# A change to a kernel

A Trainium2 kernel in raw Bass. Each change is traced through the code before it is run; then its result is given, and at the end why.

## The inputs

From the reference program:

~~~python
kernel_name = 'mk_flamingo_gated_d1_seqx_r4_e39b7e'
~~~

The reference program's inputs, by name, type and shape:

~~~text
x: float32 [8, 512, 256]
ctx_1024: float32 [8, 1601, 256]
g_xattn: float32 [1]
g_ffn: float32 [1]
L0_xattn_Wq: float32 [256, 256]
L0_xattn_Wk: float32 [256, 256]
L0_xattn_Wv: float32 [256, 256]
L0_xattn_Wo: float32 [256, 256]
L0_ffn_router_w: float32 [8, 256]
L0_ffn_w1: float32 [8, 256, 1024]
L0_ffn_w2: float32 [8, 1024, 256]
~~~

## The kernel

This version passes the check below. Parts that the changes do not touch are left out, as marked.

~~~python
from contextlib import ExitStack
import numpy as np
import concourse.bass as bass
from concourse import mybir
ALU = mybir.AluOpType
ACT = mybir.ActivationFunctionType
AX = mybir.AxisListType
F32 = mybir.dt.float32
BF16 = mybir.dt.bfloat16
I32 = mybir.dt.int32
U32 = mybir.dt.uint32
SP_ENGINE = mybir.EngineType.SP
DVE_ENGINE = mybir.EngineType.DVE
P = 128
B, N, D = 8, 512, 256
L = 1601
H = 16
DH = D // H
E, HID = 8, 1024
EPS = 1e-5
# ... lines 21 to 41 stand in the diff
PAD_ROWS = N + BLK
REGION = TOKENS + BLK
SPARE = E * REGION
NBLK = (2 * TOKENS) // BLK + E - 1
HC = HID // P
LOADS = 16 * 2 * BLOCKS
FILL_AT = {
    1: ("next", "k", 0), 3: ("next", "k", 1), 4: ("tail", "o_turn", 3), 5: ("tail", "attn_turn", 1),
    7: ("tail", "out_proj", 0), 9: ("tail", "out_proj", 1), 11: ("next", "k", 2), 13: ("next", "k", 3),
    15: ("next", "k", 4), 16: ("cur", "o_turn", 0), 18: ("next", "k", 5), 19: ("tail", "row_turn", 0),
    20: ("tail", "row_turn", 1), 22: ("tail", "logits", 0), 24: ("next", "k", 6), 26: ("next", "k", 7),
# ... lines 53 to 71 stand in the diff
EARLY_SPLIT = [piece for piece in EARLY if piece[0] in ("k", "q")]
EARLY_COPIED = [piece for piece in EARLY if piece[0] not in ("k", "q")]
BANKS_EARLY = 8
# ... lines 75 to 83 left out
class Iteration:
    def __init__(self, b, tail=True, cur=True, nxt=True):
        self.b, self.tail, self.cur, self.next = b, tail, cur, nxt
# ... lines 87 to 90 left out
        self.number = {(name, i): n for n, (_, name, i) in enumerate(order)}
# ... lines 92 to 95 left out
    def fill(self, s):
        if s not in self.table:
            return None
        kind, name, i = self.table[s]
# ... lines 100 to 109 stand in the diff
        c = i if name == "q" else KC + i
        return c, ORDER.index(c), columns(name, i)
    def made(self, name, i):
        return self.base + self.number[(name, i)] + 1
# ... lines 114 to 120 left out
def wait(eng, sem, value):
    if not (isinstance(value, int) and value <= 0):
        eng.wait_ge(sem, value)
def wait_apart(eng, sem, value, passed):
    eng.wait_ge(sem, value)
    eng.sem_inc(passed, 1)
class Chain:
    def __init__(self, eng, sem, before):
        self.eng, self.sem, self.n, self.any = eng, sem, before, False
    def __call__(self, ins):
        self.n, self.any = self.n + 1, True
        ins.then_inc(self.sem, 1)
    def settle(self):
        if self.any:
            self.eng.wait_ge(self.sem, self.n)
# ... lines 136 to 143 stand in the diff
    w1_all, w2_all, pads_in, expert_in = (keep[name] for name in ("w1_all", "w2_all", "pads_in", "expert_in"))
    x_rows = x.rearrange("b (t p) c -> b p t c", p=P)
    out_rows = out[0:TOKENS, :].rearrange("(b t p) c -> b p t c", p=P, t=NT)
    ctx_rows = ctx_t.rearrange("b (k p) l -> b p k l", p=P)
    def sb(name, shape, dt=F32):
        return ctx.enter_context(nc.sbuf_tensor(name, shape, dt))
    def sem(name):
        return ctx.enter_context(nc.semaphore(name))
    def under(weights, at, shape, dt=F32):
        n = int(np.prod(shape)) * (2 if dt == BF16 else 4) // 4
        names = " ".join("abcdef"[0:len(shape)])
# ... lines 155 to 173 stand in the diff
    x2 = sb("x2", [P, NT, D])
    routed_rows = sb("routed_rows", [P, 2, NT, ROW])
    parts = sb("parts", [P, 2, 3, N], BF16)
    resid = sb("resid", [P, 2, N])
    o_acc = sb("o_acc", [P, N])
    row_t = sb("row_t", [P, KC, N])
    projections = sb("projections", [P, 4, KC, D])
    wq_sb, wk_sb, wv_sb, wo_sb = (projections[:, i, :, :] for i in range(4))
# ... lines 182 to 184 left out
    tgx = sb("tgx", [P, 1])
    tgf = sb("tgf", [P, 1])
    negmax = sb("negmax", [P, 4, 2])
    z = sb("z", [P, RING, GH])
    rz = sb("rz", [P, RING, GH])
# ... lines 190 to 196 left out
    minus_half = sb("minus_half", [P, NT])
# ... lines 198 to 212 left out
    blocks_i = sb("blocks_i", [P, E], I32)
    blocks_of = sb("blocks_of", [P, E])
    ones_e = sb("ones_e", [P, E])
# ... lines 216 to 225 stand in the diff
    half_cols = [slice(half * N // 2, (half + 1) * N // 2) for half in range(2)]
    scores = ctx.enter_context(nc.psum_tensor("scores", [P, 2 * SLOTS, N], F32))
    acc = ctx.enter_context(nc.psum_tensor("acc", [P, N], F32))
    spare = ctx.enter_context(nc.psum_tensor("spare", [P, N], F32))
# ... lines 230 to 236 left out
    stack_in = [sem(f"stack_in_{g}") for g in range(G)]
    x_loaded = sem("x_loaded")
    ctx_loaded = sem("ctx_loaded")
    x2_loaded = sem("x2_loaded")
    scores_ready = sem("scores_ready")
    negmax_ready = sem("negmax_ready")
# ... lines 243 to 248 stand in the diff
    fill_taken = sem("fill_taken")
    early_ctx = [sem(f"early_ctx_{c}") for c in range(KCHUNK)]
    early_k_in = [sem(f"early_k_in_{half}") for half in range(2)]
    early_q_in = sem("early_q_in")
# ... lines 253 to 255 left out
    early_stored = [sem(f"early_stored_{at}") for at in range(CHUNKS)]
# ... lines 257 to 296 left out
    keep.update(room=room, projections=projections, q_stack=q_stack, parts=parts, row_t=row_t, scores=scores, spare=spare,
                plan_step=plan_step, rows_out=rows_out, x2_stored=x2_stored, last_placed=last_placed)
    passed_sp, passed_dve, passed_pool = (sem(f"passed_{e}") for e in ("sp", "dve", "pool"))
# ... lines 300 to 304 left out
    def load_w2(eng, e):
        eng.dma_start(w2_all[:, e * HC * D:(e + 1) * HC * D].rearrange("p (k c) -> p k c", k=HC),
                      w2[e].rearrange("(k p) c -> p k c", p=P)).then_inc(expert_in[e], 16)
    def load_q_block(eng, arrived, b, g, blk):
# ... lines 309 to 315 stand in the diff
    def stacks_by(b, g):
        return b * LOADS - (LOADS if b > 0 and g == 0 else 0)
    HALFWAY = KCOLS[KCHUNK // 2]
    def store_early(eng, name, i):
        at = EARLY_SPLIT.index((name, i))
        eng.wait_ge(parts_ready, at + 1)
        if name == "q":
            eng.dma_start(q_parts_dram[0, :, i * P:(i + 1) * P, :].rearrange("s p n -> p s n"),
                          early_parts[:, at, :, :]).then_inc(early_stored[at], 16)
        else:
            m, i = i // KCHUNK, i % KCHUNK
            eng.dma_start(k_parts_dram[0, :, m * P:(m + 1) * P, KCOLS[i]:KCOLS[i + 1]].rearrange("s p n -> p s n"),
                          early_parts[:, at, :, 0:KCOLS[i + 1] - KCOLS[i]]).then_inc(early_stored[at], 16)
    def stored_early(eng, *pieces):
        for piece in pieces:
            eng.wait_ge(early_stored[EARLY_SPLIT.index(piece)], 16)
    @block.sync
    def _(sp):
# ... lines 334 to 348 left out
        def load_x(it):
            sp.wait_ge(fill_taken, it.made("x_turn", 1))
            sp.dma_start(x_in[:, :, :], x_rows[it.b + 2]).then_inc(x_loaded, 16)
        def load_ctx(it):
            sp.wait_ge(fill_taken, it.made("v", VF - 1))
            sp.dma_start(ctx_sb[:, :, :], ctx_rows[it.b + 2]).then_inc(ctx_loaded, 16)
        def first():
            sp.dma_start(x_in[:, :, :], x_rows[0]).then_inc(x_loaded, 16)
            for c in range(KCHUNK):
                cols = slice(KCOLS[c], KCOLS[c + 1])
                sp.dma_start(ctx_sb[:, :, cols], ctx_rows[0][:, :, cols]).then_inc(early_ctx[c], 16)
# ... lines 360 to 363 left out
            stored_early(sp, ("k", 0), ("k", 1))
            for blk in range(BLOCKS):
                load_k_block(sp, early_k_in[0], 0, 0, blk, slice(0, HALFWAY))
# ... lines 367 to 373 stand in the diff
            sp.dma_start(x_in[:, :, :], x_rows[1]).then_inc(x_loaded, 16)
        def run(it):
            b = it.b
            if b == 0:
                sp.wait_ge(fill_taken, it.made("own_v", VF - 1))
                sp.dma_start(ctx_sb[:, :, :], ctx_rows[1]).then_inc(ctx_loaded, 16)
# ... lines 380 to 386 stand in the diff
                    wait(sp, stack_in[g], stacks_by(b, g))
                for c in ORDER[0:KCHUNK]:
                    store_parts(it, c)
            if b == 0:
                load_stacks(0, 3)
            if it.tail:
                sp.wait_ge(fill_taken, it.made("out_proj", 1))
                sp.dma_start(out_rows[b - 1], x2[:, :, :]).then_inc(x2_stored, 16)
# ... lines 395 to 397 left out
            if it.cur:
# ... lines 399 to 401 left out
                sp.dma_start(x2[:, :, :], x_rows[b]).then_inc(x2_loaded, 16)
            if it.ahead:
                load_x(it)
            if it.next:
                stores = CHUNKS // 2 * 16
# ... lines 407 to 418 stand in the diff
        def load_w1_behind(group):
            for e in range(E):
                if W1_BEHIND[e] == group:
                    load_w1(sp, e)
        def write_pads():
            sp.dma_start(routed[SPARE:SPARE + BLK, :], pad_row[:, :]).then_inc(pads_in, 16)
            sp.wait_ge(pads_known, 1)
            for e in range(E):
                at = nc.values_load(plan[0:1, e + 2 * NBLK:e + 2 * NBLK + 1], engines=[SP_ENGINE], min_val=0,
                                    max_val=SPARE - PAD_ROWS)
                sp.dma_start(routed[bass.ds(at, PAD_ROWS), :].rearrange("(k p) c -> p k c", p=P),
                             pad_row[:, :].unsqueeze(1).to_broadcast([P, PAD_ROWS // P, ROW])).then_inc(pads_in, 16)
        def last():
            b = B - 1
# ... lines 433 to 439 stand in the diff
            sp.wait_ge(vz_ready, B * STEPS)
            sp.wait_ge(pv_done, B * STEPS)
            for e in range(E):
# ... lines 443 to 445 left out
            sp.dma_start(out_rows[b], x2[:, :, :]).then_inc(x2_stored, 16)
# ... lines 447 to 450 left out
    def _(pe):
# ... lines 452 to 459 left out
        def project_k(bank, i, halves):
            m, c = i // KCHUNK, i % KCHUNK
            for k in halves:
                mm = pe.matmul(bank[:, 0:KCOLS[c + 1] - KCOLS[c]], wk_sb[:, k, m * P:(m + 1) * P],
# ... lines 464 to 474 stand in the diff
                pe.transpose(bank[:, 0:P], ones[:, :], ident[:, :])
        def first():
            pe.wait_ge(constants, 1)
            keep_warm(acc, WARM_TURNS)
            for n, (name, i) in enumerate(EARLY):
# ... lines 480 to 497 left out
                bank = early_bank(n)
# ... lines 499 to 507 left out
        def fill(it, name, i, halves):
# ... lines 509 to 555 left out
            if 1 in halves:
                mm.then_inc(fill_ready, 1)
        def first_logits(it):
            pe.wait_ge(fill_taken, it.made("logits", 0) - 1)
            for t in range(NT // 2):
# ... lines 561 to 597 stand in the diff
                if it.cur:
                    unit_scores(it.b, s, 0)
                for f, halves in it.halves(s):
                    fill(it, *f, halves)
# ... lines 602 to 605 left out
                if s >= 2 and it.cur:
                    weigh(it.b, s - 2)
                if s < 2 and it.tail:
                    weigh(it.b - 1, STEPS + s - 2)
        def last():
# ... lines 611 to 625 stand in the diff
                pe.wait_ge(acc_taken, B * G + half)
                for t in half_tiles[half]:
                    mm = pe.transpose(scores[:, half, t * P:(t + 1) * P], o_acc[:, t * P:(t + 1) * P], ident[:, :])
# ... lines 629 to 669 left out
    def _(act):
        def first():
# ... lines 672 to 677 left out
            for n, (name, i) in enumerate(EARLY):
                act.wait_ge(early_ready, n + 1)
                bank = early_bank(n)
                if name in ("q", "k"):
                    cols = columns(name, i)
                    act.activation(early_parts[:, EARLY_SPLIT.index((name, i)), 0, 0:cols], bank[:, 0:cols], ACT.Copy,
                                   scale=D ** -0.5 if name == "q" else 1.0).then_inc(high_ready, 1)
                elif name == "x_turn":
                    act.copy(x_t[:, i, :], bank[:, :]).then_inc(early_copied, 1)
                else:
                    act.copy(v_ones[0][:, 2 * i:2 * i + 2, :, 0:DH],
                             bank[:, :].rearrange("p (t h c) -> p t h c", t=2, h=H)).then_inc(early_copied, 1)
            act.wait_ge(gates_in, 32)
            act.wait_ge(tanh_ready, 1)
            act.activation(tgx[:, :], gx[:, :], ACT.Tanh).then_inc(tanh_ready, 1)
            act.activation(tgf[:, :], gf[:, :], ACT.Tanh).then_inc(tanh_ready, 1)
        def take(it, name, i):
            b = it.b
            if name in ("q", "k"):
                c, at, n = it.chunk(name, i)
                act.wait_ge(fill_ready, it.made(name, i))
                wait(act, parts_stored[c % 2], (b * (CHUNKS // 2) + at // 2) * 16)
                act.activation(parts[:, c % 2, 0, 0:n], spare[:, 0:n], ACT.Copy,
                               scale=D ** -0.5 if name == "q" else 1.0).then_inc(high_ready, 1)
            elif name in ("v", "own_v"):
# ... lines 703 to 712 stand in the diff
            elif name == "logits":
                act.wait_ge(fill_taken, it.made("logits", 0))
                act.activation(prob[:, 1, :, :], prob[:, 0, :, :], ACT.Exp).then_inc(route_exp, 1)
        def last():
            for half in range(2):
                act.wait_ge(last_attn_turned, half + 1)
                act.copy(attn_t[:, 1, half_cols[half]], scores[:, half, half_cols[half]]).then_inc(last_attn_copied, 1)
            for half, k in ((0, 0), (0, 1), (1, 0)):
                act.wait_ge(last_rows_turned, 2 * half + k + 1)
                act.copy(row_t[:, k, half_cols[half]], scores[:, 2 * half + k, half_cols[half]]).then_inc(last_row_t_by_act, 1)
            act.wait_ge(last_logits_shifted, 1)
            act.activation(prob[:, 1, :, :], prob[:, 0, :, :], ACT.Exp).then_inc(route_exp, 1)
        def run(it):
            b = it.b
            for s in range(STEPS):
                if b == 0 and s < RING:
# ... lines 729 to 751 stand in the diff
        first()
        over_batches(act, run)
# ... lines 754 to 766 stand in the diff
            chain(dve.tensor_reduce(top[:, k, :], values, AX.X, ALU.max))
            yield
            chain(dve.tensor_tensor(tmp[:, 0, :, :], values, bc(top[:, k, :]), ALU.is_equal))
# ... lines 770 to 777 left out
        def first():
# ... lines 779 to 790 left out
            for at, (name, i) in enumerate(EARLY_SPLIT):
                n = EARLY.index((name, i))
                cols = columns(name, i)
# ... lines 794 to 802 left out
        def take(it, name, i):
# ... lines 804 to 808 left out
            elif name in ("q", "k"):
                c, at, n = it.chunk(name, i)
# ... lines 811 to 814 left out
            elif name == "o_turn":
                of = spare[:, :].rearrange("p (t j c) -> p t j c", t=NT, j=GH)
                dve.reciprocal(rden[:, :, :], of[:, :, :, DH]).then_inc(rden_ready, 1)
                dve.wait_ge(rden_ready, b * G + i + 1 if i < G - 1 else b * G)
                dve.tensor_tensor(attn[:, :, i * GH * DH:(i + 1) * GH * DH].rearrange("p t (j c) -> p t j c", j=GH),
                                  of[:, :, :, 0:DH], rden[:, :, :].unsqueeze(3).to_broadcast([P, NT, GH, DH]),
                                  ALU.mult).then_inc(fill_taken, 1)
            elif name == "out_proj":
# ... lines 823 to 826 left out
                dve.scalar_tensor_tensor(out=view, in0=spare[:, :], scalar=tgx[:, 0:1], in1=view,
                                         op0=ALU.mult, op1=ALU.add).then_inc(fill_taken, 1)
            elif name == "logits":
                lg = spare[:, 0:NT * E].rearrange("p (t e) -> p t e", t=NT)
                dve.tensor_reduce(top[:, 7, :], lg, AX.X, ALU.max).then_inc(logits_max, 1)
                dve.wait_ge(logits_max, b)
                dve.tensor_tensor(prob[:, 0, :, :], lg, bc(top[:, 7, :]), ALU.subtract).then_inc(fill_taken, 1)
            elif name == "pads":
# ... lines 835 to 840 stand in the diff
        def route(b, chain):
            dve.wait_ge(route_exp, b)
            chain(dve.tensor_reduce(top[:, 6, :], prob[:, 1, :, :], AX.X, ALU.add))
# ... lines 844 to 872 left out
        def place_rows(it, chain):
            dve.wait_ge(fill_taken, it.made("prefix", 0))
# ... lines 875 to 883 left out
            chain(dve.tensor_copy(routed_rows[:, :, :, D + 1].bitcast(U32),
                                  token[:, :].unsqueeze(1).to_broadcast([P, 2, NT])))
            yield
# ... lines 887 to 918 stand in the diff
                    if p == 1 and it.tail and s in (OUT + 1, OUT + 2):
                        for t in range(2 * (s - OUT - 1), 2 * (s - OUT)):
                            dve.bn_stats(stats2[:, t, :], x2[:, t, :]).then_inc(stats2_done, 1)
# ... lines 922 to 947 left out
        def last():
            b = B - 1
            reciprocals(b, STEPS - 1)
            dve.wait_ge(pv_done, B * STEPS)
            for cols in half_cols:
                dve.tensor_copy(o_acc[:, cols], acc[:, cols]).then_inc(acc_taken, 1)
            for half in range(2):
                turned_o = scores[:, half, :].rearrange("p (t j c) -> p t j c", t=NT, j=GH)
                tiles = slice(2 * half, 2 * half + 2)
                dve.wait_ge(last_o_turned, half + 1)
                dve.reciprocal(rden[:, tiles, :], turned_o[:, tiles, :, DH]).then_inc(rden_ready, 1)
                dve.wait_ge(rden_ready, B * G + half)
                dve.tensor_tensor(attn[:, tiles, (G - 1) * GH * DH:].rearrange("p t (j c) -> p t j c", j=GH),
                                  turned_o[:, tiles, :, 0:DH], rden[:, tiles, :].unsqueeze(3).to_broadcast([P, 2, GH, DH]),
                                  ALU.mult).then_inc(last_attn_ready, 1)
            dve.wait_ge(x2_loaded, B * 16)
# ... lines 964 to 970 stand in the diff
                    dve.bn_stats(stats2[:, t, :], x2[:, t, :]).then_inc(stats2_done, 1)
                for t in half_tiles[half]:
# ... lines 973 to 982 left out
            dve.tensor_copy(row_t[:, 1, half_cols[1]], scores[:, 3, half_cols[1]]).then_inc(last_row_t_by_dve, 1)
            logits = spare[:, 0:NT * E].rearrange("p (t e) -> p t e", t=NT)
            dve.wait_ge(last_logits_ready, 1)
            dve.tensor_reduce(top[:, 7, :], logits, AX.X, ALU.max).then_inc(logits_max, 1)
            dve.wait_ge(logits_max, B)
# ... lines 988 to 1044 left out
    def _(pool):
# ... lines 1046 to 1063 left out
        def one_over_deviation(mv, rstd, step, before):
            pool.tensor_scalar(rstd[:, 0, :], mv[:, :, 1], EPS, None, ALU.add).then_inc(step, 1)
            pool.wait_ge(step, before + 1)
            pool.tensor_tensor(rstd[:, 1, :], rstd[:, 0, :], minus_half[:, :], ALU.pow).then_inc(step, 1)
# ... lines 1068 to 1071 left out
        def first():
# ... lines 1073 to 1076 left out
            for blk in range(BLOCKS):
                load_q_block(pool, early_q_in, 0, 0, blk)
            for i in range(KCHUNK, 2 * KCHUNK):
                store_early(pool, "k", i)
            store_early(pool, "q", 1)
# ... lines 1082 to 1101 stand in the diff
                    weigh_values(b - 1, STEPS - 1)
                if it.tail and s == OUT + 4:
                    wait_apart(pool, mv2_ready, b * NT, passed_pool)
                    one_over_deviation(mv2, rstd2, rstd2_step, (b - 1) * 2)
                    pool.wait_ge(rows_out, (b - 1) * 2 * NT * 16 + 16)
                if it.tail and s in (OUT + 4, OUT + 5):
                    by_row(ALU.subtract, routed_rows[:, 1, :, :], x2, mv2[:, :, 0], s - OUT - 4).then_inc(centred2, 1)
                if it.tail and s in (OUT + 5, OUT + 6):
                    pool.wait_ge(centred2, 2 * b)
                    by_row(ALU.mult, routed_rows[:, 0, :, :], routed_rows[:, 1, :, :], rstd2[:, 1, :], s - OUT - 5).then_inc(rows_ready, 1)
                if it.tail and s in (OUT + 6, OUT + 7):
                    pool.wait_ge(rows_ready, 2 * b)
                    by_row(ALU.mult, routed_rows[:, 1, :, :], routed_rows[:, 1, :, :], rstd2[:, 1, :], s - OUT - 6).then_inc(rows1_ready, 1)
# ... lines 1115 to 1123 left out
                if f and f[0] in ("q", "k"):
                    name, i = f
                    c, at, n = it.chunk(name, i)
# ... lines 1127 to 1130 left out
                if f and f[0] in ("q", "k"):
                    name, i = f
                    c, at, n = it.chunk(name, i)
# ... lines 1134 to 1144 left out
        def last():
            b = B - 1
            weigh_values(b, STEPS - 1)
            for half in range(2):
                tiles = slice(2 * half, 2 * half + 2)
# ... lines 1150 to 1153 left out
            for half in range(2):
                tiles = slice(2 * half, 2 * half + 2)
# ... lines 1156 to 1168 left out
def experts(nc, ctx, block, keep, routed, out):
    ident, plan, w1_all, w2_all = (keep[name] for name in ("ident", "plan", "w1_all", "w2_all"))
# ... lines 1171 to 1175 left out
    def sb(name, shape, dt=F32):
        return ctx.enter_context(nc.sbuf_tensor(name, shape, dt))
    def sem(name):
        return ctx.enter_context(nc.semaphore(name))
    rows = keep["parts"][:, :, :, :].rearrange("p s k n -> p (s k n)").bitcast(F32)[:, 0:2 * ROW].rearrange("p (s c) -> p s c", s=2)
# ... lines 1181 to 1192 left out
    turned = sem("turned")
# ... lines 1194 to 1210 left out
    def _(sp):
# ... lines 1212 to 1214 left out
        def load(j, slot):
            at = nc.values_load(plan[0:1, bass.ds(j + NBLK, 1)], engines=[SP_ENGINE], min_val=0, max_val=SPARE)
# ... lines 1217 to 1325 left out
    def _(pool):
# ... lines 1327 to 1329 left out
        pool.wait_ge(keep["x2_stored"], B * 16)
        pool.wait_ge(keep["rows_out"], B * 2 * NT * 16 + 16)
# ... lines 1332 to 1338 left out
        add(0, 0)
        over_blocks(pool, lambda j, slot, last: add(j, slot))
        pool.wait_ge(added, NBLK * 16)
# ... lines 1342 to 1348 stand in the diff
                                    ("plan", 3 * NBLK, I32), ("w1_all", E * KC * HID, F32),
                                    ("w2_all", E * HC * D, F32))}
        for name in ("built", "pads_in"):
            keep[name] = ctx.enter_context(nc.semaphore(name))
        keep["expert_in"] = [ctx.enter_context(nc.semaphore(f"expert_in_{e}")) for e in range(E)]
# ... lines 1354 to 1357 left out
def kernel(**inputs):
    import numpy as np
    import concourse.bacc as bacc
# ... lines 1361 to 1370 stand in the diff
        ("wk_t", turned(inputs["L0_xattn_Wk"])),
        ("wv_t", turned(inputs["L0_xattn_Wv"])),
        ("wo_t", turned(inputs["L0_xattn_Wo"])),
        ("router_t", turned(inputs["L0_ffn_router_w"])),
# ... lines 1375 to 1384 left out
~~~

## The check

Each version is built for the chip and then run in the instruction-level simulator with its race detector on. The run must end, and the outputs must be finite and agree with the reference within bounds. A version can fail by a data race, a semaphore race, a deadlock, NaN or inf, wrong values, a read of memory that it has not written, or a refusal by the build. The simulator fills memory that was never written with NaN and refuses most reads of bytes that still belong to an earlier tile. The race detector takes semaphore waits and drains, with what follows from them, as order. Queue order serves between TensorE's matmuls and transposes, except in the row-tile case below; on another engine it does not order a compute instruction's write after an earlier compute instruction's read, whatever the distance. It also counts as data races, when nothing orders them, two engines on one PSUM bank and 32-partition quadrant, reads included; two matmuls from different row tiles of one tiling mode into one bank and quadrant; and two Pool instructions in which different Q7 cores both read or both write the same 16 partitions, the cores being counted from each operand's start partition. A wait on an engine's compute instruction covers its earlier compute instructions. Most reads of SBUF or PSUM bytes last written under another tensor's name are refused, padding included.

## Change 1, to the kernel above

~~~diff
--- before.py
+++ after.py
@@ -21,21 +21,28 @@
 PLAN_STEPS = 17
 KC = D // P
 NT = N // P
-LT = (L + P - 1) // P
+LT = L // P
+LAST_TILE = LT * P
+REST = L - 1 - LAST_TILE
+TAIL_ROWS = 32
+LONE = LAST_TILE + REST
+LONE_AT = LONE + H // 4 - 1
+LK = LONE_AT + TAIL_ROWS
+VT = LT + 2
 GH = 4
 G = H // GH
-STEPS = G * LT
-UNITS = 2 * STEPS
+GROUP_STEPS = LT + 1
+STEPS = G * GROUP_STEPS
 RING = 4
 SLOTS = 3
 K_PART = (0, 0, 0, 1, 1, 1, 2, 2)
 Q_PART = (0, 1, 2, 0, 1, 2, 0, 1)
 BLOCKS = len(K_PART)
 KCHUNK = 4
-KCOLS = [(L * i) // KCHUNK for i in range(KCHUNK + 1)]
+KCOLS = [(LK * i) // KCHUNK for i in range(KCHUNK + 1)]
 KCMAX = max(KCOLS[i + 1] - KCOLS[i] for i in range(KCHUNK))
 CHUNKS = KC + KC * KCHUNK
-VF = (LT + 1) // 2
+VF = VT // 2
 TOKENS = B * N
 ROW = D + 2
 BLK = 128
@@ -53,19 +60,32 @@
     27: ("next", "x_turn", 0), 28: ("next", "x_turn", 1), 29: ("cur", "o_turn", 1), 31: ("next", "q", 0),
     33: ("next", "q", 1), 35: ("next", "v", 0), 37: ("next", "v", 1), 38: ("tail", "prefix", 0),
     40: ("next", "v", 2), 42: ("next", "v", 3), 44: ("next", "v", 4), 46: ("next", "v", 5),
-    47: ("next", "v", 6), 48: ("cur", "attn_turn", 0), 49: ("cur", "o_turn", 2),
+    48: ("next", "v", 6), 49: ("cur", "attn_turn", 0), 50: ("cur", "o_turn", 2),
 }
 LAST_BATCH_FILL_AT = {**FILL_AT, 44: ("tail", "pads", 0)}
 HALVED = ("k", "q", "v", "own_v", "out_proj")
 LAST_V = (("v", VF - 1), ("own_v", VF - 1))
+def lone_groups(b, g):
+    if b == 0:
+        return range(g, g + 2) if g % 2 == 0 else range(0)
+    return range(G) if g == 0 else range(0)
+def units_of(b, s):
+    g, lt = s // GROUP_STEPS, s % GROUP_STEPS
+    return 2 if lt < LT or len(lone_groups(b, g)) else 1
+def units_by(b, s):
+    return sum(units_of(i, j) for i in range(b) for j in range(STEPS)) + sum(units_of(b, j) for j in range(s))
+def lone_units(b, g):
+    return sum(1 for i in range(b + 1) for j in range(G if i < b else g + 1) if len(lone_groups(i, j)))
+def units_by_group(b, g):
+    return units_by(b, g * GROUP_STEPS)
 FIRST_BATCH_FILL_AT = {
-    1: ("cur", "own_v", 3), 3: ("cur", "own_v", 4), 5: ("cur", "own_v", 5), 6: ("cur", "own_v", 6),
+    1: ("cur", "own_v", 3), 3: ("cur", "own_v", 4), 5: ("cur", "own_v", 5), 7: ("cur", "own_v", 6),
     11: ("next", "k", 0), 13: ("next", "k", 1), 15: ("next", "k", 2), 16: ("cur", "o_turn", 0),
     18: ("next", "k", 3), 20: ("next", "k", 4), 22: ("next", "k", 5), 24: ("next", "k", 6), 26: ("next", "k", 7),
     27: ("next", "x_turn", 0), 28: ("next", "x_turn", 1), 29: ("cur", "o_turn", 1), 31: ("next", "q", 0),
     33: ("next", "q", 1), 35: ("next", "v", 0), 37: ("next", "v", 1), 39: ("next", "v", 2), 41: ("next", "v", 3),
-    42: ("cur", "o_turn", 2), 44: ("next", "v", 4), 46: ("next", "v", 5), 47: ("next", "v", 6),
-    48: ("cur", "attn_turn", 0),
+    42: ("cur", "o_turn", 2), 44: ("next", "v", 4), 46: ("next", "v", 5), 48: ("next", "v", 6),
+    49: ("cur", "attn_turn", 0),
 }
 EARLY = (("k", 0), ("k", 1), ("x_turn", 0), ("x_turn", 1), ("k", 2), ("q", 0), ("k", 3), ("k", 4), ("k", 5), ("k", 6),
          ("k", 7), ("q", 1), ("v", 0), ("v", 1), ("v", 2))
@@ -100,10 +120,10 @@
         return (name, i) if {"tail": self.tail, "cur": self.cur, "next": self.next}[kind] else None
     def halves(self, s):
         now, after = self.fill(s), self.fill(s + 1)
-        begun = after and after[0] in HALVED and after not in LAST_V
+        begun = after and after[0] in HALVED
         assert not (begun and now) or now[0] in HALVED
         if now:
-            split = now[0] in HALVED and now not in LAST_V
+            split = now[0] in HALVED
             return [(now, (1,) if split else (0, 1))]
         return [(after, (0,))] if begun else []
     def chunk(self, name, i):
@@ -136,8 +156,6 @@
 def in_turn(chain, steps):
     chain.settle()
     next(steps, None)
-def rows_of(lt):
-    return min(P, L - lt * P)
 def attention_and_routing(nc, ctx, block, keep, x, ctx_t, g_xattn, g_ffn, wq_t, wk_t, wv_t, wo_t, router_t,
                           w1, w2, out, routed, q_parts_dram, k_parts_dram):
     ident, tri, ones, pad_row, plan = (keep[name] for name in ("ident", "tri", "ones", "pad_row", "plan"))
@@ -155,19 +173,23 @@
         flat = weights[:, at:at + n]
         return (flat.bitcast(dt) if dt != F32 else flat).rearrange(
             f"p ({names}) -> p {names}", **{"abcdef"[i]: n for i, n in enumerate(shape)})
-    GROUP_K, W1_SIZE, W2_SIZE = GH * L // 2, KC * HID, HC * D
+    GROUP_K, W1_SIZE, W2_SIZE = GH * LK // 2, KC * HID, HC * D
     k_at = [g * GROUP_K for g in range(G - 1)] + [E * W1_SIZE - GROUP_K]
-    k_stacks = [under(w1_all, at, [GH, L], BF16) for at in k_at]
-    ctx_sb = under(w1_all, (G - 1) * GROUP_K, [KC, L])
-    V_SIZE = LT * H * (DH + 1)
+    k_stacks = [under(w1_all, at, [GH, LK], BF16) for at in k_at]
+    ctx_sb = under(w1_all, (G - 1) * GROUP_K, [KC, LK])
+    V_SIZE = VT * H * (DH + 1)
     v_at = [RING * GH * N, E * W2_SIZE - V_SIZE]
     probs = under(w2_all, 0, [RING, GH, N])
-    v_ones = [under(w2_all, at, [LT, H, DH + 1]) for at in v_at]
+    v_ones = [under(w2_all, at, [VT, H, DH + 1]) for at in v_at]
     W1_BEHIND = [max([g + 1 for g in range(G) if k_at[g] < (e + 1) * W1_SIZE and e * W1_SIZE < k_at[g] + GROUP_K] or [1])
                  for e in range(E)]
     W2_EARLY = [e for e in range(E) if e * W2_SIZE >= v_at[0] and (e + 1) * W2_SIZE <= v_at[1]]
     q_stack = sb("q_stack", [P, G, GH, N], BF16)
     vz = sb("vz", [P, RING, GH, 32])
+    lone_probs = sb("lone_probs", [P, N])
+    lone_vz = sb("lone_vz", [P, H, DH + 1])
+    lone_rz = sb("lone_rz", [P, 1])
+    own_rows = sb("own_rows", [P, 2, H])
     room = sb("room", [P, 4, NT * D])
     x_in, attn = (room[:, i, :].rearrange("p (t c) -> p t c", t=NT) for i in (0, 2))
     x_t, attn_t = (room[:, i, :].rearrange("p (k n) -> p k n", k=KC) for i in (1, 3))
@@ -216,10 +238,8 @@
     last_of = sb("last_of", [P, E])
     pad_at = sb("pad_at", [P, E])
     number = sb("number", [P, NBLK])
-    past = sb("past", [P, NBLK, E])
-    expert_f = sb("expert_f", [P, NBLK])
-    first_f = sb("first_f", [P, NBLK])
-    row_f = sb("row_f", [P, NBLK])
+    past = room[:, 1, 0:NBLK * E].rearrange("p (n e) -> p n e", e=E)
+    expert_f, first_f, row_f = (room[:, 1, (E + i) * NBLK:(E + i + 1) * NBLK] for i in range(3))
     early_parts = under(w2_all, 0, [CHUNKS, 3, N], BF16)
     EARLY_PART = 3 * N // 2
     half_tiles = [range(2 * half, 2 * half + 2) for half in range(2)]
@@ -243,6 +263,9 @@
     exp_done = sem("exp_done")
     rz_ready = sem("rz_ready")
     vz_ready = sem("vz_ready")
+    lone_rz_ready = sem("lone_rz_ready")
+    lone_vz_ready = sem("lone_vz_ready")
+    own_rows_step = sem("own_rows_step")
     pv_done = sem("pv_done")
     acc_taken = sem("acc_taken")
     fill_ready = sem("fill_ready")
@@ -309,7 +332,7 @@
         eng.dma_start(q_stack[slice(blk, P, BLOCKS), g, :, :],
                       q_parts_dram[b % 2, Q_PART[blk], g * GH * DH:(g + 1) * GH * DH, :].rearrange(
                           "(h c) n -> c h n", c=DH)).then_inc(arrived, 16)
-    def load_k_block(eng, arrived, b, g, blk, cols=slice(0, L)):
+    def load_k_block(eng, arrived, b, g, blk, cols=slice(0, LK)):
         eng.dma_start(k_stacks[g][slice(blk, P, BLOCKS), :, cols],
                       k_parts_dram[b % 2, K_PART[blk], g * GH * DH:(g + 1) * GH * DH, cols].rearrange(
                           "(h c) n -> c h n", c=DH)).then_inc(arrived, 16)
@@ -367,7 +390,7 @@
             store_early(sp, "k", 3)
             stored_early(sp, ("k", 2), ("k", 3))
             for blk in range(BLOCKS):
-                load_k_block(sp, early_k_in[1], 0, 0, blk, slice(HALFWAY, L))
+                load_k_block(sp, early_k_in[1], 0, 0, blk, slice(HALFWAY, LK))
             stored_early(sp, ("q", 0))
             load_stacks(0, 1)
             sp.wait_ge(early_copied, KC)
@@ -380,7 +403,7 @@
                 stored_early(sp, ("q", 1), *(("k", i) for i in range(KCHUNK, 2 * KCHUNK)))
                 load_stacks(0, 2)
             if it.cur and b > 0:
-                wait(sp, scores_ready, b * UNITS)
+                wait(sp, scores_ready, units_by(b, 0))
                 load_stacks(b, 3)
             if it.next:
                 for g in range(G):
@@ -407,12 +430,12 @@
                 store_parts(it, 0)
                 wait_apart(sp, parts_stored[0], (b + 1) * stores, passed_sp)
                 wait_apart(sp, parts_stored[1], (b + 1) * stores - 16, passed_sp)
-                sp.wait_ge(scores_ready, b * UNITS + 2 * LT)
+                sp.wait_ge(scores_ready, units_by_group(b, 1))
                 load_stacks(b + 1, 0)
                 store_parts(it, 1)
                 wait_apart(sp, parts_stored[1], (b + 1) * stores, passed_sp)
                 for g in range(1, G - 1):
-                    sp.wait_ge(scores_ready, b * UNITS + (g + 1) * 2 * LT)
+                    sp.wait_ge(scores_ready, units_by_group(b, g + 1))
                     load_stacks(b + 1, g)
             if it.ahead:
                 load_ctx(it)
@@ -433,7 +456,7 @@
             for e in W2_EARLY:
                 load_w2(sp, e)
             for group in range(1, G + 1):
-                sp.wait_ge(scores_ready, b * UNITS + group * 2 * LT)
+                sp.wait_ge(scores_ready, units_by_group(b, group))
                 load_w1_behind(group)
                 if group == G - 1:
                     write_pads()
@@ -464,11 +487,16 @@
                                ctx_sb[:, k, KCOLS[c]:KCOLS[c + 1]], start=(k == 0), stop=(k == KC - 1))
             return mm
         def project_v(bank, i, halves):
-            for lt in (2 * i + h for h in halves if 2 * i + h < LT):
-                r = rows_of(lt)
+            for lt in (2 * i + h for h in halves):
+                cols = slice((lt % 2) * D, (lt % 2 + 1) * D)
                 for k in range(KC):
-                    mm = pe.matmul(bank[0:r, (lt % 2) * D:(lt % 2 + 1) * D], ctx_sb[:, k, lt * P:lt * P + r],
-                                   wv_sb[:, k, :], start=(k == 0), stop=(k == KC - 1))
+                    if lt == LT:
+                        for twice in range(2):
+                            mm = pe.matmul(bank[REST * twice:REST * (twice + 1), cols], ctx_sb[:, k, LAST_TILE:LAST_TILE + REST],
+                                           wv_sb[:, k, :], start=(k == 0), stop=(k == KC - 1))
+                    else:
+                        rows = ctx_sb[:, k, lt * P:(lt + 1) * P] if lt < LT else ctx_sb[:, k, LONE_AT:LONE_AT + 1].to_broadcast([P, P])
+                        mm = pe.matmul(bank[:, cols], rows, wv_sb[:, k, :], start=(k == 0), stop=(k == KC - 1))
             return mm
         def keep_warm(bank, turns):
             for _ in range(turns):
@@ -561,37 +589,60 @@
                 for k in range(KC):
                     pe.matmul(spare[:, t * E:(t + 1) * E], row_t[:, k, t * P:(t + 1) * P],
                               router_sb[:, k, :], start=(k == 0), stop=(k == KC - 1))
+        def stack_here(b, g):
+            wait(pe, stack_in[g], stacks_by(b + 1, g))
+            if b == 0 and g == 0:
+                pe.wait_ge(early_q_in, 16 * BLOCKS)
+                pe.wait_ge(early_k_in[0], 16 * BLOCKS)
         def unit_scores(b, s, p):
-            u = 2 * s + p
-            g, lt = s // LT, s % LT
+            if p >= units_of(b, s):
+                return
+            g, lt = s // GROUP_STEPS, s % GROUP_STEPS
+            u = units_by(b, s) + p
             if lt == 0 and p == 0:
-                wait(pe, stack_in[g], stacks_by(b + 1, g))
-                if b == 0 and g == 0:
-                    pe.wait_ge(early_q_in, 16 * BLOCKS)
-                    pe.wait_ge(early_k_in[0], 16 * BLOCKS)
+                stack_here(b, g)
             if b == 0 and g == 0 and p == 0 and lt == HALFWAY // P:
                 pe.wait_ge(early_k_in[1], 16 * BLOCKS)
-            wait(pe, exp_done, b * UNITS + (u - SLOTS + 1 if u >= SLOTS else (-1, 0, -2)[u]))
-            if b == 0 and u < SLOTS:
+            if lt == LT and p == 1:
+                for of in lone_groups(b, g):
+                    stack_here(b, of)
+            wait(pe, exp_done, u - SLOTS + 1)
+            if u < SLOTS:
                 held = EARLY[u * 2 + 1 + BANKS_EARLY]
                 if held in EARLY_SPLIT:
                     pe.wait_ge(early_split, EARLY_SPLIT.index(held) + 1)
                 else:
                     pe.wait_ge(early_copied, EARLY_COPIED.index(held) + 1)
-            for j in (2 * p, 2 * p + 1):
-                r = rows_of(lt)
-                mm = pe.matmul(scores[0:r, 2 * (u % SLOTS) + j % 2, :], k_stacks[g][:, j, lt * P:lt * P + r],
-                               q_stack[:, g, j, :], start=True, stop=True)
+            bank = 2 * (u % SLOTS)
+            if lt < LT:
+                for j in (2 * p, 2 * p + 1):
+                    mm = pe.matmul(scores[:, bank + j % 2, :], k_stacks[g][:, j, lt * P:(lt + 1) * P],
+                                   q_stack[:, g, j, :], start=True, stop=True)
+            elif p == 0:
+                for j in range(GH):
+                    mm = pe.matmul(scores[REST * (j % 2):REST * (j % 2 + 1), bank + j // 2, :],
+                                   k_stacks[g][:, j, LAST_TILE:LAST_TILE + REST], q_stack[:, g, j, :], start=True, stop=True)
+            else:
+                groups = lone_groups(b, g)
+                for of in groups:
+                    for j in range(GH):
+                        mm = pe.matmul(scores[32 * j:32 * j + TAIL_ROWS, bank, :],
+                                       k_stacks[of][:, j, LONE_AT - of:LONE_AT - of + TAIL_ROWS], q_stack[:, of, j, :],
+                                       start=(of == groups[0]), stop=(of == groups[-1]))
             mm.then_inc(scores_ready, 1)
         def weigh(b, s):
-            lt = s % LT
-            r = rows_of(lt)
+            g, lt = s // GROUP_STEPS, s % GROUP_STEPS
             pe.wait_ge(vz_ready, b * STEPS + s + 1)
             if lt == 0:
-                wait(pe, acc_taken, b * G + s // LT)
+                wait(pe, acc_taken, b * G + g)
             for j in range(GH):
-                mm = pe.matmul(acc[32 * j:32 * j + 32, :], vz[0:r, s % RING, j, :], probs[0:r, s % RING, j, :],
-                               start=(lt == 0), stop=(lt == LT - 1))
+                mm = pe.matmul(acc[32 * j:32 * j + 32, :], vz[:, s % RING, j, :],
+                               probs[:, s % RING, j if lt < LT else j // 2, :], start=(lt == 0), stop=False)
+            if lt == LT:
+                pe.wait_ge(lone_vz_ready, lone_units(b, g))
+                for j in range(GH):
+                    mm = pe.matmul(acc[32 * j:32 * j + DH + 1, :], lone_vz[:, g * GH + j, :], lone_probs[:, :],
+                                   start=False, stop=True)
             mm.then_inc(pv_done, 1)
         def run(it):
             for s in range(STEPS):
@@ -611,15 +662,15 @@
             b = B - 1
             fills = Iteration(b, nxt=False)
             def project(t, k):
-                return pe.matmul(scores[:, 2 + (t + 2) % NT, 0:D], attn_t[:, k, t * P:(t + 1) * P], wo_sb[:, k, :],
+                return pe.matmul(scores[:, 2 + t, 0:D], attn_t[:, k, t * P:(t + 1) * P], wo_sb[:, k, :],
                                  start=(k == 0), stop=(k == KC - 1))
             weigh(b, STEPS - 2)
             pe.wait_ge(fill_taken, fills.base + fills.fills)
-            pe.wait_ge(exp_done, B * UNITS - 2)
+            pe.wait_ge(exp_done, units_by(B, 0) - 2)
             for t in half_tiles[0]:
                 project(t, 0)
             weigh(b, STEPS - 1)
-            pe.wait_ge(exp_done, B * UNITS)
+            pe.wait_ge(exp_done, units_by(B, 0))
             for t in half_tiles[1]:
                 project(t, 0)
             for half in range(2):
@@ -703,10 +754,8 @@
                 act.wait_ge(fill_ready, it.made(name, i))
                 if (name, i) == ("v", 0) and b > 0:
                     act.wait_ge(vz_ready, b * STEPS)
-                m = min(2, LT - 2 * i)
-                r = rows_of(2 * i) if m == 1 else P
-                act.copy(v_ones[(b + 1 if name == "v" else b) % 2][0:r, 2 * i:2 * i + m, :, 0:DH],
-                         spare[0:r, 0:m * D].rearrange("p (t h c) -> p t h c", t=m, h=H)).then_inc(fill_taken, 1)
+                act.copy(v_ones[(b + 1 if name == "v" else b) % 2][:, 2 * i:2 * i + 2, :, 0:DH],
+                         spare[:, :].rearrange("p (t h c) -> p t h c", t=2, h=H)).then_inc(fill_taken, 1)
             elif name == "x_turn":
                 act.wait_ge(fill_ready, it.made(name, i))
                 act.copy(x_t[:, i, :], spare[:, :]).then_inc(fill_taken, 1)
@@ -729,23 +778,23 @@
                     for at in range(CHUNKS):
                         if s * GH * N < (at + 1) * EARLY_PART and at * EARLY_PART < (s + 1) * GH * N:
                             act.wait_ge(early_stored[at], 16)
-                if s < STEPS - 1 and it.fill(s) and it.fill(s)[0] != "logits":
+                if s < STEPS - 1 and it.fill(s) and it.fill(s)[0] != "logits" and it.fill(s) not in LAST_V:
                     take(it, *it.fill(s))
                 if s == LOGITS + 1 and it.tail:
                     take(it, "logits", 0)
                 if not it.cur:
                     continue
-                for p in range(2):
-                    u = 2 * s + p
-                    lt = s % LT
-                    r = rows_of(lt)
-                    act.wait_ge(negmax_ready, b * UNITS + u + 1)
+                for p in range(units_of(b, s)):
+                    u = units_by(b, s) + p
+                    act.wait_ge(negmax_ready, u + 1)
                     if p == 0:
                         wait(act, pv_done, b * STEPS + s - RING + 1)
-                    for j in (2 * p, 2 * p + 1):
-                        e = act.activation(probs[0:r, s % RING, j, :], scores[0:r, 2 * (u % SLOTS) + j % 2, :],
-                                           ACT.Exp, bias=negmax[0:r, u % 4, j % 2:j % 2 + 1],
-                                           accum_out=z[0:r, s % RING, j:j + 1])
+                    alone = s % GROUP_STEPS == LT and p == 1
+                    for j in (2 * p,) if alone else (2 * p, 2 * p + 1):
+                        e = act.activation(lone_probs[:, :] if alone else probs[:, s % RING, j, :],
+                                           scores[:, 2 * (u % SLOTS) + j % 2, :],
+                                           ACT.Exp, bias=negmax[:, u % 4, j % 2:j % 2 + 1],
+                                           accum_out=z[:, s % RING, j:j + 1])
                     e.then_inc(exp_done, 1)
                 if s == STEPS - 1 and it.fill(s):
                     take(it, *it.fill(s))
@@ -754,13 +803,29 @@
         last()
     @block.vector
     def _(dve):
-        for tile, value in ((v_ones[0][:, :, :, DH], 1.0), (v_ones[1][:, :, :, DH], 1.0), (vz[:, :, :, :], 0.0), (minus_half[:, :], -0.5),
+        for tile, value in ((v_ones[0][:, 0:LT, :, DH], 1.0), (v_ones[1][:, 0:LT, :, DH], 1.0), (vz[:, :, :, :], 0.0), (minus_half[:, :], -0.5),
                             (zero[:, :], 0.0), (seen[:, :], 0.0), (ones_e[:, :], 1.0)):
             dve.memset(tile, value).then_inc(dve_setup, 1)
         for e in range(E):
             dve.memset(region_at[:, e:e + 1], float(e * REGION)).then_inc(dve_setup, 1)
             dve.memset(first_of[:, e:e + 1], float(E - e)).then_inc(dve_setup, 1)
         dve.wait_ge(dve_setup, DVE_SETUP)
+        own = Chain(dve, own_rows_step, 0)
+        own(dve.memset(own_rows[:, :, :], 0.0))
+        own.settle()
+        own(dve.memset(own_rows[0:REST, 0, 0::2], 1.0))
+        own(dve.memset(own_rows[REST:P, 0, 1::2], 1.0))
+        for g in reversed(range(G)):
+            for j in range(GH):
+                own(dve.memset(own_rows[32 * j:32 * j + g + 1, 1, g * GH + j:g * GH + j + 1], 1.0))
+            own.settle()
+            if g:
+                for j in range(GH):
+                    own(dve.memset(own_rows[32 * j:32 * j + g, 1, g * GH + j:g * GH + j + 1], 0.0))
+        own.settle()
+        for tiles in v_ones:
+            own(dve.tensor_copy(tiles[:, LT:VT, :, DH], own_rows[:, :, :]))
+        own.settle()
         def bc(ap):
             return ap.unsqueeze(2).to_broadcast([P, NT, E])
         def pick(chain, k, values, free):
@@ -835,6 +900,10 @@
                 dve.tensor_tensor(pad_at[:, :], spare[:, 0:E], region_at[:, :], ALU.add).then_inc(fill_taken, 1)
                 dve.wait_ge(fill_taken, it.made("pads", 0))
                 dve.tensor_copy(plan[:, 2 * NBLK:2 * NBLK + E], pad_at[:, :]).then_inc(pads_known, 1)
+            elif name in ("v", "own_v"):
+                dve.tensor_tensor(v_ones[(b + 1 if name == "v" else b) % 2][:, LT:VT, :, 0:DH],
+                                  spare[:, :].rearrange("p (t h c) -> p t h c", t=2, h=H),
+                                  own_rows[:, :, :].unsqueeze(3).to_broadcast([P, 2, H, DH]), ALU.mult).then_inc(fill_taken, 1)
             elif name == "prefix":
                 dve.tensor_tensor(slot[:, :, :], spare[:, 0:NT * E].rearrange("p (t e) -> p t e", t=NT),
                                   region_at[:, :].unsqueeze(1).to_broadcast([P, NT, E]), ALU.add).then_inc(fill_taken, 1)
@@ -887,32 +956,36 @@
             chain(dve.tensor_scalar(token[:, :], token[:, :], float(N), None, ALU.add))
             yield
         def reciprocals(b, s):
-            r = rows_of(s % LT)
-            dve.wait_ge(exp_done, b * UNITS + 2 * s + 2)
-            dve.reciprocal(rz[0:r, s % RING, :], z[0:r, s % RING, :]).then_inc(rz_ready, 1)
+            dve.wait_ge(exp_done, units_by(b, s + 1))
+            sums = z[:, s % RING, :]
+            if s % GROUP_STEPS == LT:
+                sums = z[:, s % RING, 0:2].unsqueeze(2).to_broadcast([P, 2, 2])
+            dve.reciprocal(rz[:, s % RING, :], sums).then_inc(rz_ready, 1)
+            if s % GROUP_STEPS == LT and units_of(b, s) == 2:
+                dve.reciprocal(lone_rz[:, :], z[:, s % RING, 2:3]).then_inc(lone_rz_ready, 1)
         def take_acc(b, g):
-            dve.wait_ge(pv_done, b * STEPS + (g + 1) * LT)
+            dve.wait_ge(pv_done, b * STEPS + (g + 1) * GROUP_STEPS)
             dve.tensor_copy(o_acc[:, :], acc[:, :]).then_inc(acc_taken, 1)
         def run(it):
             b = it.b
             for s in range(STEPS):
                 for p in range(2):
-                    if it.cur:
-                        u = 2 * s + p
-                        r = rows_of(s % LT)
-                        dve.wait_ge(scores_ready, b * UNITS + u + 1)
-                        dve.tensor_reduce(negmax[0:r, u % 4, :], scores[0:r, 2 * (u % SLOTS):2 * (u % SLOTS) + 2, :],
+                    if it.cur and p < units_of(b, s):
+                        u = units_by(b, s) + p
+                        n = 1 if s % GROUP_STEPS == LT and p == 1 else 2
+                        dve.wait_ge(scores_ready, u + 1)
+                        dve.tensor_reduce(negmax[:, u % 4, 0:n], scores[:, 2 * (u % SLOTS):2 * (u % SLOTS) + n, :],
                                           AX.X, ALU.max, negate=True).then_inc(negmax_ready, 1)
                     if p == 1 and s == 1 and it.tail:
                         take_acc(b - 1, G - 1)
-                    if p == 1 and it.cur and s in (LT + 1, 2 * LT + 1, 3 * LT + 1):
-                        take_acc(b, s // LT - 1)
+                    if p == 1 and it.cur and s in (GROUP_STEPS + 1, 2 * GROUP_STEPS + 1, 3 * GROUP_STEPS + 1):
+                        take_acc(b, s // GROUP_STEPS - 1)
                     if p == 1 and s == 0 and it.tail:
                         reciprocals(b - 1, STEPS - 1)
                     if p == 1 and s > 0 and it.cur:
                         reciprocals(b, s - 1)
                     f = it.fill(s)
-                    if f and f[0] not in ("v", "own_v", "x_turn") and p == (f[0] in ("q", "k")):
+                    if f and (f[0] not in ("v", "own_v", "x_turn") or f in LAST_V) and p == (f[0] in ("q", "k")):
                         take(it, *f)
                     if p == 1 and it.tail and s == OUT:
                         dve.wait_ge(fill_taken, it.made("out_proj", 1))
@@ -964,7 +1037,7 @@
             for half in range(2):
                 for t in half_tiles[half]:
                     dve.wait_ge(last_projected, t + 1)
-                    dve.scalar_tensor_tensor(out=x2[:, t, :], in0=scores[:, 2 + (t + 2) % NT, 0:D], scalar=tgx[:, 0:1],
+                    dve.scalar_tensor_tensor(out=x2[:, t, :], in0=scores[:, 2 + t, 0:D], scalar=tgx[:, 0:1],
                                              in1=x2[:, t, :], op0=ALU.mult, op1=ALU.add).then_inc(last_x2_ready, 1)
                 for t in half_tiles[half]:
                     dve.wait_ge(last_x2_ready, t + 1)
@@ -1082,20 +1155,26 @@
             pool.dma_start(out[TOKENS:TOKENS + P, :], pad_row[:, 0:D]).then_inc(rows_out, 16)
             pool.wait_ge(early_copied, len(EARLY_COPIED))
         def weigh_values(b, s):
-            g, lt = s // LT, s % LT
-            r = rows_of(lt)
+            g, lt = s // GROUP_STEPS, s % GROUP_STEPS
             pool.wait_ge(rz_ready, b * STEPS + s + 1)
             wait(pool, pv_done, b * STEPS + s - RING + 1)
-            pool.tensor_tensor(vz[0:r, s % RING, :, 0:DH + 1], v_ones[b % 2][0:r, lt, g * GH:(g + 1) * GH, :],
-                               rz[0:r, s % RING, :].unsqueeze(2).to_broadcast([r, GH, DH + 1]),
+            pool.tensor_tensor(vz[:, s % RING, :, 0:DH + 1], v_ones[b % 2][:, lt, g * GH:(g + 1) * GH, :],
+                               rz[:, s % RING, :].unsqueeze(2).to_broadcast([P, GH, DH + 1]),
                                ALU.mult).then_inc(vz_ready, 1)
+            if lt == LT and units_of(b, s) == 2:
+                groups = lone_groups(b, g)
+                heads = slice(groups[0] * GH, (groups[-1] + 1) * GH)
+                pool.wait_ge(lone_rz_ready, lone_units(b, g))
+                pool.tensor_tensor(lone_vz[:, heads, :], v_ones[b % 2][:, LT + 1, heads, :],
+                                   lone_rz[:, :].unsqueeze(2).to_broadcast([P, len(groups) * GH, DH + 1]),
+                                   ALU.mult).then_inc(lone_vz_ready, 1)
         def run(it):
             b = it.b
             for s in range(STEPS):
                 if s == 0 and it.cur and b > 0:
                     pool.wait_ge(fill_taken, it.base)
                 if it.cur and s >= 1:
-                    if s <= LT and ("own_v", (s - 1) // 2) in it.number:
+                    if s <= GROUP_STEPS and ("own_v", (s - 1) // 2) in it.number:
                         pool.wait_ge(fill_taken, it.made("own_v", (s - 1) // 2))
                     weigh_values(b, s - 1)
                 if it.tail and s == 0:
@@ -1342,7 +1421,7 @@
 def flamingo_block(nc, x, ctx_t, g_xattn, g_ffn, wq_t, wk_t, wv_t, wo_t, router_t, w1, w2, out):
     routed = nc.dram_tensor("routed", (SPARE + BLK, ROW), F32, kind="Internal").ap()
     q_parts_dram = nc.dram_tensor("q_parts", (2, 3, D, N), BF16, kind="Internal").ap()
-    k_parts_dram = nc.dram_tensor("k_parts", (2, 3, D, L), BF16, kind="Internal").ap()
+    k_parts_dram = nc.dram_tensor("k_parts", (2, 3, D, LK), BF16, kind="Internal").ap()
     with ExitStack() as ctx:
         keep = {name: ctx.enter_context(nc.sbuf_tensor(name, [P, n], dt))
                 for name, n, dt in (("ident", P, F32), ("tri", P, F32), ("ones", P, F32), ("pad_row", ROW, F32),
@@ -1361,10 +1440,13 @@
     from concourse.bass_utils import run_bass_kernel_spmd
     def turned(a):
         return np.ascontiguousarray(np.swapaxes(np.asarray(a), -1, -2))
+    def lone_apart(a):
+        gap = np.zeros((B, D, LK - L), a.dtype)
+        return np.concatenate([a[:, :, 0:LONE], gap[:, :, 0:LONE_AT - LONE], a[:, :, LONE:], gap[:, :, LONE_AT - LONE:]], axis=2)
     nc = bacc.Bacc("TRN2", target_bir_lowering=False, num_devices=1)
     given = [
         ("x", np.ascontiguousarray(inputs["x"])),
-        ("ctx_t", turned(inputs["ctx_1024"])),
+        ("ctx_t", lone_apart(turned(inputs["ctx_1024"]))),
         ("g_xattn", np.ascontiguousarray(inputs["g_xattn"])),
         ("g_ffn", np.ascontiguousarray(inputs["g_ffn"])),
         ("wq_t", turned(inputs["L0_xattn_Wq"])),
~~~

### Trace

1. The diff, in order.
- Constants: LT=12, LAST_TILE=1536, REST=64, LONE=1600, LONE_AT=1603, LK=1635, VT=14, GROUP_STEPS=13, STEPS=52, VF=7.
- Fill tables: the last v, own_v, attn_turn and o_turn fills move by a step. Unit-counting helpers are added, and `halves` now splits the last V fill.
- Buffers under w1_all and w2_all grow to LK and VT. lone_probs, lone_vz, lone_rz and own_rows are new. The past, expert_f, first_f and row_f buffers move into `room[:, 1]`.
- Semaphores lone_rz_ready, lone_vz_ready and own_rows_step are new. The SP waits now use units_by.
- PE: project_v, unit_scores, weigh, and in last() both the bank map of `project` and its waits.
- ACT: full-row exps and a lone exp. DVE: masks, last V, reciprocals, negmax, last bank map. Pool: lone weighting.
- Host: the context gets zero columns around key 1600.

2. Aliased regions. GROUP_K=4*1635/2=3270, so k_at = 0, 3270, 6540, 13114. ctx_sb occupies 9810 to 13080, which is below 13114. V_SIZE=14*16*17=3808, so v_ones start at 8192 (ending at 12000) and at 12576. early_parts ends at 7680. W2_EARLY stays experts 4 and 5, inside 8192 to 12288, clear of v_ones[1], which batch 7 uses. NBLK=71, so the moved plan buffers need 11*71=781 of 1024 words. No overlap appears.

3. Does the mask select the right rows? Channel 0 is 1 on rows 0:64 for even heads and on 64:128 for odd heads. In channel 1, group g sets rows 32j to 32j+g to one, settles, then zeroes 32j to 32j+g-1, which leaves row 32j+g. `own.settle()` separates the overlapping writes. All starts are multiples of 32. v_ones column DH of tiles 12 and 13 comes from the tensor_copy, then settle, so it is written before use.

4. Does the lone key reach that row? `LONE_AT - of` places column 1603 at row `of`, with zero columns elsewhere: columns 1600 to 1602 and 1604 to 1634 are host zeros. Accumulation over groups starts with `start=(of == groups[0])` in each quadrant 32j, so the groups in different quadrants do not clear one another. Rows without a key score 0 and stay finite. The values agree.

5. Tail tile. Heads 0 and 1 share one bank at partitions 0:64 and 64:128; heads 2 and 3 share the next. Exp gives z columns 0 and 1, and `sums` broadcasts them as z0,z0,z1,z1. weigh reads `probs[..., j // 2, :]` with masked vz. The math closes. The output of that reciprocal is [P,4] against an input of [P,2,2]. The element counts agree at 4; whether the builder demands equal ranks is not printed, so nothing rests on it.

6. project_v: tile 12 writes REST rows twice, in quadrants 0-1 and 2-3, columns 0:256. Tile 13 writes columns 256:512 after tile 12 is finished, so clearing written-bits then loses no partial sum. DVE multiplies the whole spare by own_rows. SBUF second input, PSUM first: one PSUM tensor input, as the Trainium skill's PSUM page allows.

7. Lone buffers' reuse. In batch 0 they are made at steps 12 and 38. ACT at step 38 waits for pv_done 35, which covers weigh 12 and weigh 25, the readers of the first lone_probs. In batch 1, step 12 waits for 52+9=61, beyond batch 0's 52. lone_units gives 1,1,2,2 for batch 0 and 3 for batch 1, matching one increment per lone unit. lone_rz rewrite at step 38 follows exps that waited on pv_done, hence on the older Pool read. These close.

8. Stacks. In batches above 0 the lone unit at step 12 waits through stack_here for all four groups. SP loads group 3 at the start of run, after units_by(b,0), and groups 0 to 2 during the batch before. In batch 0, group 3 is wanted at step 38, while its load follows the chunk stores of the k and q fills, which are placed by step 33. No cycle is visible. Replacing `load_stacks(b+1, g)` thresholds by units_by_group(b, g+1) comes after the lone reads.

9. Unit ring. Batch 0 has 48*2+4+2=102 units. Each later batch has 96+4+1=101. The total is 102+7*101=809. u is global, so slot u%3 is consistent, and `wait(pe, exp_done, u - SLOTS + 1)` frees the slot: for u=3, exp_done 1 covers unit 0. For u=102, the first of batch 1, it waits 100, covering unit 99, which holds the same slot 0. This closes for the ordinary units.

10. The end of the ring is the next question. Batch 7's step 50 owns units 806 and 807; step 51 (lt=12, g=3, no lone groups) owns only unit 808. Slots: 806%3=2 (banks 4,5), 807%3=0 (banks 0,1), 808%3=1 (banks 2,3).

11. PE last() does `weigh(b, STEPS - 2)`, waits for fills, then `pe.wait_ge(exp_done, units_by(B, 0) - 2)`, that is 807, covering units 0 to 806. Then it runs `project(t, 0)` for t=0,1 into `scores[:, 2 + t, 0:D]`, which is banks 2 and 3. Those hold unit 808's scores. Is 808's exp covered otherwise? weigh of step 50 needs vz_ready of step 50, hence exps up to 807 only. The fill wait ends with o_turn 2 at step 50, whose DVE take precedes step 51's tensor_reduce. The wait for `units_by(B, 0)`, 809, comes only after these projections and weigh(51).

12. In the old code the last units were local 102 and 103, slots 0 and 1, and `2 + (t + 2) % NT` sent t=0,1 to banks 4 and 5, which the -2 wait did free. The new map sends them to the bank pair still being read by DVE's negmax reduce and ACT's two exps. Nothing printed orders PE's write after those reads. Batch 7's DVE wait on scores_ready 809 orders the read after the scores only, not before the overwrite.

13. DVE's last reads also use `2 + t`, so both ends agree on addresses; the fault is only the order. The first half transposes use banks 0 and 1 after the 809 wait.

14. Weighing: the ring, masks and lone buffers close. The certain defect is the missing order between the PE writes to banks 2 and 3 and unit 808's readers, in the same quadrants. The race detector should report it whether or not the timing corrupts values. The builder's view of the reciprocal shapes is a lesser risk. A data race is forecast.

Verdict before the run: it fails with a data race (chance of passing: 8 in 100).

### Result

The version failed with a data race.

~~~text
PsumBankConflict: PSUM bank conflict (core 0): PE WRITE(scores) and the earlier Activation READ(scores) both use PSUM bank 2, partitions 0-31, and nothing orders them: the earlier instruction is Activation instruction #1766 and engine PE is only synchronized with Activation instructions through #1765.
Prior Instruction I-10491 : ACT Activation wait:S[pv_done]>=412 out=[dt.float32@w2_all_set+6144:[[16384, 128], [1, 512]], dt.float32@z_set+12:[[16, 128], [1, 1]]] in=[dt.float32@scores_set+1024:[[3072, 128], [1, 512]], dt.float32@negmax_set:[[8, 128], [1, 1]], 1, 0] func=ActivationFunctionType.Exp 
Current Instruction I-7166 :  PE Matmult wait:S[exp_done]>=807 out=[dt.float32@scores_set+1024:[[3072, 128], [1, 256]]] in=[dt.float32@projections_set+1536:[[2048, 128], [1, 256]], dt.float32@room_set+3072:[[4096, 128], [1, 128]]] start_tensor_calc=True stop_tensor_calc=False tile_size=(128, 128) tile_position=(0, 0) 
~~~

## Trying a fix

Steps 11 and 12 found it: Matmult I-7166, after `wait:S[exp_done]>=807`, writes bank 2 while Activation I-10491, an exp of unit 808, is unordered; `2 + t` set it off. The first two tiles need banks 4 and 5 in `project` and in the vector engine's read.

~~~diff
--- before.py
+++ after.py
@@ -663,5 +663,5 @@
             fills = Iteration(b, nxt=False)
             def project(t, k):
-                return pe.matmul(scores[:, 2 + t, 0:D], attn_t[:, k, t * P:(t + 1) * P], wo_sb[:, k, :],
+                return pe.matmul(scores[:, 2 + (t + 2) % NT, 0:D], attn_t[:, k, t * P:(t + 1) * P], wo_sb[:, k, :],
                                  start=(k == 0), stop=(k == KC - 1))
             weigh(b, STEPS - 2)
@@ -1038,5 +1038,5 @@
                 for t in half_tiles[half]:
                     dve.wait_ge(last_projected, t + 1)
-                    dve.scalar_tensor_tensor(out=x2[:, t, :], in0=scores[:, 2 + t, 0:D], scalar=tgx[:, 0:1],
+                    dve.scalar_tensor_tensor(out=x2[:, t, :], in0=scores[:, 2 + (t + 2) % NT, 0:D], scalar=tgx[:, 0:1],
                                              in1=x2[:, t, :], op0=ALU.mult, op1=ALU.add).then_inc(last_x2_ready, 1)
                 for t in half_tiles[half]:
~~~

Count 807 covers unit 806, the last user of banks 4 and 5, which tiles 0 and 1 now take; its exps follow its negmax reduce. Tiles 2 and 3 take banks 2 and 3 after count 809. No count or space changes. The remaining risk lies behind the stop: the plan buffers moved into `room[:, 1]` and the expert phase, whose lines are mostly left out. A pass is likely. Chance of passing: 80 in 100.

The patched version passed the check.

The run confirms that the restored map cures the race; the patched version was not run on a chip. Neither hunk ran alone. Of the change it takes back only the new tile-to-bank map. "The first two tiles need banks 4 and 5" holds only under the 807 wait: awaiting 809 before these projections would also have ordered them. The forecast's doubt about `room[:, 1]` and the expert phase rested on left-out lines; the run met no fault there.

## Why change 1 failed

The deciding rule, in the check's text and the Trainium skill's PSUM page, is that two engines on one bank and quadrant need an order. Before the change, the wait at the total minus 2 and the old map gave that order together. The page describes `PSUM_COLLISION` and wrong reads, and PE could also overwrite unread scores, so a chip is exposed too (not run).

The trace in hindsight. The trace's forecast was right; steps 10 to 12 decided it, and 102 + 7*101 = 809 stands as step 9 has it. Two steps are false in part: step 12 says that nothing printed orders PE's write after DVE's negmax reduce, and step 8 puts the batch 0 load of group 3 behind too many stores.

Step 12's ACT pair is the one reported, and it is unordered. Its DVE pair is ordered: at step 51 DVE issues unit 808's `tensor_reduce` at p = 0 and `reciprocals(b, s - 1)` at p = 1, Pool's `weigh_values` for step 50 waits for that reciprocal's `rz_ready`, and PE's `weigh(b, STEPS - 2)` waits for its `vz_ready`. A wait on an engine's compute instruction covers its earlier compute instructions, so the reduce comes before the projections, and the words "unit 808's readers" in step 14 hold for ACT only.

The patched version keeps the [P,4] output against the [P,2,2] input of step 5, so that doubt is settled for the build and the simulator. The same pass bears on the masks, lone buffers and enlarged aliases. In step 8, `load_stacks(0, 3)` follows the stores of `ORDER[0:KCHUNK]`, four chunks, but comes before `store_parts(it, 0)` and `store_parts(it, 1)`, the stores of the two q chunks. Step 8's "No cycle is visible" rested partly on left-out lines of the SP stores.

To carry over. When a change alters how many units pass through a PSUM ring, recompute which slot the final units occupy, and check that every epilogue write made under a "total minus n" wait goes to a bank which that count has freed.
